# A change to a kernel

A Trainium2 kernel in Tile. Each change is traced through the code before it is run; then its result is given, and at the end why.

## The inputs

From the reference program:

~~~python
kernel_name = 'mk_recurrent_d1_jaxref_r4_57a778'
~~~

The reference program's inputs, by name, type and shape:

~~~text
L0_attn_x: float32 [16, 512, 256]
L0_attn_ln0_w: float32 [256]
L0_attn_ln0_b: float32 [256]
L0_attn_ln1_w: float32 [256]
L0_attn_ln1_b: float32 [256]
L0_attn_ln2_w: float32 [256]
L0_attn_ln2_b: float32 [256]
L0_attn_time_decay: float32 [256]
L0_attn_time_first: float32 [256]
L0_attn_tmk: float32 [256]
L0_attn_tmv: float32 [256]
L0_attn_tmr: float32 [256]
L0_attn_Wk: float32 [256, 256]
L0_attn_Wv: float32 [256, 256]
L0_attn_Wr: float32 [256, 256]
L0_attn_Wo: float32 [256, 256]
L0_attn_cmk: float32 [256]
L0_attn_cmr: float32 [256]
L0_attn_Wfk: float32 [1024, 256]
L0_attn_Wfr: float32 [256, 256]
L0_attn_Wfv: float32 [256, 1024]
L0_ffn_Wg: float32 [256, 8]
L0_ffn_W1: float32 [8, 256, 512]
L0_ffn_W2: float32 [8, 512, 256]
~~~

## The kernel

This version passes the check below.

~~~python
from contextlib import ExitStack
import concourse.bass as bass
import concourse.tile as tile
from concourse import mybir
from concourse.masks import make_identity
from concourse._compat import with_exitstack
F32 = mybir.dt.float32
I32 = mybir.dt.int32
AF = mybir.ActivationFunctionType
ALU = mybir.AluOpType
AX = mybir.AxisListType
PSUM = bass.MemoryType.PSUM
EPS = 1e-5
P = 128
VECS = ["ln1_w", "ln1_b", "ln2_w", "ln2_b", "time_decay", "time_first", "tmk", "tmv", "tmr", "cmk", "cmr"]
@with_exitstack
def rwkv_times_moe_kernel(ctx: ExitStack, tc: tile.TileContext, a, out: bass.AP):
    nc = tc.nc
    x = a["x"]
    B, T, C = x.shape
    E = a["Wg"].shape[1]
    F = a["W1"].shape[2]
    H = a["WfkT"].shape[1]
    NJ = T // P
    NC = C // P
    NF = F // P
    NH = H // P
    NT = B * NJ
    CAP = max(1, B * T // E)
    assert B * E == P and NC == 2 and NF == 4 and NH == 8 and T == 512
    const = ctx.enter_context(tc.tile_pool(name="const", bufs=1))
    work = ctx.enter_context(tc.tile_pool(name="work", bufs=1))
    pp_tr = ctx.enter_context(tc.tile_pool(name="pp_tr", bufs=2, space=PSUM))
    pp_mm = ctx.enter_context(tc.tile_pool(name="pp_mm", bufs=3, space=PSUM))
    pp_ot = ctx.enter_context(tc.tile_pool(name="pp_ot", bufs=2, space=PSUM))
    pp_sm = ctx.enter_context(tc.tile_pool(name="pp_sm", bufs=1, space=PSUM))
    ident = const.tile([P, P], F32, name="ident")
    make_identity(nc, ident)
    eps_t = const.tile([P, 1], F32, name="eps_t")
    nc.vector.memset(eps_t, EPS)
    lag = const.tile([P, P], I32, name="lag")
    nc.gpsimd.iota(lag, [[1, P]], base=0, channel_multiplier=-1)
    same = const.tile([P, P], F32, name="same")
    before = const.tile([P, P], F32, name="before")
    lagm = const.tile([P, P], I32, name="lagm")
    nc.vector.tensor_single_scalar(lagm, lag, E - 1, ALU.bitwise_and)
    nc.vector.tensor_scalar(same, lagm, 0.0, None, ALU.is_equal)
    nc.vector.tensor_scalar(before, lag, 0.0, None, ALU.is_gt)
    nc.vector.tensor_tensor(before, before, same, ALU.mult)
    order = const.tile([P, E], F32, name="order")
    for e in range(E):
        nc.vector.memset(order[:, e : e + 1], float(E - e))
    wg = const.tile([P, NC, E], F32, name="wg")
    nc.sync.dma_start(wg, a["Wg"].rearrange("(c p) e -> p c e", p=P))
    NV = len(VECS)
    rows = const.tile([NV * NC, P], F32, name="rows")
    for i, n in enumerate(VECS):
        nc.scalar.dma_start(rows[i * NC : (i + 1) * NC, :], a[n].rearrange("(c p) -> c p", p=P))
    ln0w = const.tile([P, C], F32, name="ln0w")
    ln0b = const.tile([P, C], F32, name="ln0b")
    nc.scalar.dma_start(ln0w, a["ln0_w"].partition_broadcast(P))
    nc.scalar.dma_start(ln0b, a["ln0_b"].partition_broadcast(P))
    cols = const.tile([P, NV * NC], F32, name="cols")
    ps_c = pp_sm.tile([P, NV * NC], F32, tag="sm", name="ps_c")
    nc.tensor.transpose(ps_c, rows, ident[: NV * NC, : NV * NC])
    nc.vector.tensor_copy(cols, ps_c)
    rest = const.tile([P, NV * NC], F32, name="rest")
    nc.vector.tensor_scalar(rest, cols, -1.0, 1.0, ALU.mult, ALU.add)
    i_td = VECS.index("time_decay") * NC
    wcol = const.tile([P, NC], F32, name="wcol")
    nc.scalar.activation(wcol, cols[:, i_td : i_td + NC], AF.Exp)
    nc.vector.tensor_scalar(wcol, wcol, -1.0, None, ALU.mult)
    def col(name, h, of=cols):
        i = VECS.index(name) * NC + h
        return of[:, i : i + 1]
    def weight(name, n_in, n_out):
        t = const.tile([P, n_in, n_out], F32, name=f"{name}_sb")
        nc.gpsimd.dma_start(t, a[name].rearrange("(c p) o -> p c o", p=P))
        return t
    wk = weight("WkT", NC, C)
    wv = weight("WvT", NC, C)
    wr = weight("WrT", NC, C)
    wo = weight("WoT", NC, C)
    wfk = weight("WfkT", NC, H)
    wfr = weight("WfrT", NC, C)
    wfv = weight("WfvT", NH, C)
    w1 = const.tile([P, E, NC, F], F32, name="w1_sb")
    w2 = const.tile([P, E, NF, C], F32, name="w2_sb")
    for e in range(E):
        nc.gpsimd.dma_start(w1[:, e], a["W1"][e].rearrange("(c p) f -> p c f", p=P))
        nc.gpsimd.dma_start(w2[:, e], a["W2"][e].rearrange("(c p) d -> p c d", p=P))
    mv_all = const.tile([P, NT, 2], F32, name="mv_all")
    rs_all = const.tile([P, NT], F32, name="rs_all")
    prob = const.tile([P, NT, E], F32, name="prob")
    gate = const.tile([P, NT, E], F32, name="gate")
    def load_x(b, name):
        t = work.tile([P, NJ, C], F32, tag="x", bufs=2, name=f"{name}{b}")
        nc.sync.dma_start(t, x[b].rearrange("(j p) c -> p j c", p=P))
        return t
    def ln_stats(src, mv, rs, name):
        st = work.tile([P, NJ, 6], F32, tag="st", bufs=2, name=f"st_{name}")
        for j in range(NJ):
            nc.vector.bn_stats(st[:, j, :], src[:, j, :])
        for j in range(NJ):
            nc.vector.bn_aggr(mv[:, j, :], st[:, j, :])
        sd = work.tile([P, NJ], F32, tag="sd", bufs=2, name=f"sd_{name}")
        nc.scalar.activation(sd, mv[:, :, 1], AF.Sqrt, bias=eps_t)
        nc.vector.reciprocal(rs, sd)
    def normalize(dst, src, mv, rs):
        for j in range(NJ):
            nc.vector.tensor_scalar(
                dst[:, j, :], src[:, j, :], mv[:, j, 0:1], rs[:, j : j + 1], ALU.subtract, ALU.mult
            )
    def transposed(src, h, name):
        ps = pp_tr.tile([P, T], F32, tag="tr", name=f"{name}_{h}")
        for j in range(NJ):
            nc.tensor.transpose(ps[:, j * P : (j + 1) * P], src[:, j, h * P : (h + 1) * P], ident)
        return ps
    def normalized_x(b, xt, name):
        g = slice(b * NJ, (b + 1) * NJ)
        xn = work.tile([P, NJ, C], F32, tag="tok", bufs=2, name=f"xn_{name}{b}")
        normalize(xn, xt, mv_all[:, g, :], rs_all[:, g])
        xnT = work.tile([P, NC, T], F32, tag="xnT", bufs=2, name=f"xnT_{name}{b}")
        for h in range(NC):
            ps = transposed(xn, h, f"xnps_{name}{b}")
            nc.any.tensor_copy(xnT[:, h, :], ps)
        return xn, xnT
    for b in range(B):
        g = slice(b * NJ, (b + 1) * NJ)
        xt = load_x(b, "xa")
        ln_stats(xt, mv_all[:, g, :], rs_all[:, g], f"a{b}")
        _, xnT = normalized_x(b, xt, "a")
        lg = pp_sm.tile([P, NJ, E], F32, tag="sm", name=f"lg{b}")
        for j in range(NJ):
            for h in range(NC):
                nc.tensor.matmul(
                    lg[:, j, :], lhsT=xnT[:, h, j * P : (j + 1) * P], rhs=wg[:, h, :],
                    start=(h == 0), stop=(h == NC - 1),
                )
        nc.vector.tensor_copy(prob.rearrange("p (j b) e -> p j b e", b=B)[:, :, b, :], lg)
    def over_e(t):
        return t[:, :, None].to_broadcast([P, NT, E])
    def route():
        buf = work.tile([P, 4, T], F32, tag="act", bufs=3, name="route_buf")
        red = work.tile([P, NT], F32, tag="red", name="red")
        nc.vector.tensor_reduce(red, prob, AX.X, ALU.max)
        nc.vector.tensor_tensor(prob, prob, over_e(red), ALU.subtract)
        nc.scalar.activation(prob, prob, AF.Exp)
        nc.vector.tensor_reduce(red, prob, AX.X, ALU.add)
        nc.vector.reciprocal(red, red)
        nc.vector.tensor_tensor(prob, prob, over_e(red), ALU.mult)
        pe = buf[:, 0, :]
        ps = pp_tr.tile([P, T], F32, tag="tr", name="ps_pe")
        for j in range(NJ):
            nc.tensor.transpose(ps[:, j * P : (j + 1) * P], prob[:, j * B : (j + 1) * B, :], ident)
        nc.vector.tensor_copy(pe, ps)
        junk = buf[:, 1, :]
        thr = const.tile([P, 1], I32, name="thr")
        nc.vector.memset(thr, 0)
        for bit in range(29, -1, -1):
            cand = work.tile([P, 1], I32, tag="cand", bufs=2, name=f"cand{bit}")
            cnt = work.tile([P, 1], F32, tag="cnt", bufs=2, name=f"cnt{bit}")
            enough = work.tile([P, 1], I32, tag="enough", bufs=2, name=f"enough{bit}")
            nc.vector.tensor_single_scalar(cand, thr, 1 << bit, ALU.bitwise_or)
            nc.vector.tensor_scalar(junk, pe, cand.bitcast(F32), None, ALU.is_ge, ALU.add, accum_out=cnt)
            total = pp_sm.tile([P, 1], F32, tag="sm", name=f"total{bit}")
            nc.tensor.matmul(total, lhsT=same, rhs=cnt, start=True, stop=True)
            nc.vector.tensor_scalar(enough, total, float(CAP), None, ALU.is_ge)
            nc.vector.copy_predicated(thr, enough, cand)
        thr_f = thr.bitcast(F32)
        gt = buf[:, 1, :]
        eq = buf[:, 2, :]
        n_gt = work.tile([P, 1], F32, tag="n_gt", name="n_gt")
        n_eq = work.tile([P, 1], F32, tag="n_eq", name="n_eq")
        nc.vector.tensor_scalar(gt, pe, thr_f, None, ALU.is_gt, ALU.add, accum_out=n_gt)
        nc.vector.tensor_scalar(eq, pe, thr_f, None, ALU.is_equal, ALU.add, accum_out=n_eq)
        room = work.tile([P, 1], F32, tag="room", name="room")
        tot = pp_sm.tile([P, 1], F32, tag="sm", name="tot_gt")
        nc.tensor.matmul(tot, lhsT=same, rhs=n_gt, start=True, stop=True)
        nc.vector.tensor_scalar(room, tot, -1.0, float(CAP), ALU.mult, ALU.add)
        prior = work.tile([P, 1], F32, tag="prior", name="prior")
        tot2 = pp_sm.tile([P, 1], F32, tag="sm", name="tot_eq")
        nc.tensor.matmul(tot2, lhsT=before, rhs=n_eq, start=True, stop=True)
        nc.vector.tensor_copy(prior, tot2)
        rank = buf[:, 3, :]
        nc.vector.tensor_tensor_scan(rank, eq, eq, prior, ALU.add, ALU.max)
        nc.vector.scalar_tensor_tensor(eq, rank, room, eq, ALU.is_le, ALU.mult)
        nc.vector.tensor_tensor(gt, gt, eq, ALU.add)
        sel = buf[:, 2, :].rearrange("p (t e) -> p t e", e=E)
        ps2 = pp_tr.tile([P, T], F32, tag="tr", name="ps_sel")
        for j in range(NJ):
            nc.tensor.transpose(ps2[:, j * P : (j + 1) * P], gt[:, j * P : (j + 1) * P], ident)
        nc.vector.tensor_copy(buf[:, 2, :], ps2)
        anys = work.tile([P, NT], F32, tag="red", name="anys")
        nc.vector.tensor_reduce(anys, sel, AX.X, ALU.max)
        nc.vector.tensor_scalar(anys, anys, -1.0, 1.0, ALU.mult, ALU.add)
        nc.vector.tensor_tensor(sel, sel, over_e(anys), ALU.max)
        score = buf[:, 3, :].rearrange("p (t e) -> p t e", e=E)
        nc.vector.tensor_tensor(score, prob, sel, ALU.mult)
        nc.vector.scalar_tensor_tensor(score, sel, -1.0, score, ALU.add, ALU.add)
        best = work.tile([P, NT], F32, tag="best", name="best")
        nc.vector.tensor_reduce(best, score, AX.X, ALU.max)
        nc.vector.tensor_tensor(sel, score, over_e(best), ALU.is_equal)
        nc.vector.tensor_tensor(sel, sel, order[:, None, :].to_broadcast([P, NT, E]), ALU.mult)
        first = work.tile([P, NT], F32, tag="red", name="first")
        nc.vector.tensor_reduce(first, sel, AX.X, ALU.max)
        nc.vector.tensor_tensor(sel, sel, over_e(first), ALU.is_equal)
        nc.vector.tensor_tensor(gate, sel, over_e(best), ALU.mult)
    def f4(name):
        return work.tile([P, NC, T], F32, tag="f4", bufs=6, name=name)
    def shifted_norm(src, mv, rs, wname, bname, name):
        n = work.tile([P, NJ, C], F32, tag="tok", bufs=2, name=f"n_{name}")
        normalize(n, src, mv, rs)
        hp = work.tile([P, NC, T + 1], F32, tag="hp", bufs=1, name=f"hp_{name}")
        nc.gpsimd.memset(hp[:, :, 0:1], 0.0)
        for h in range(NC):
            ps = transposed(n, h, f"nps_{name}")
            nc.scalar.activation(hp[:, h, 1:], ps, AF.Identity, bias=col(bname, h), scale=col(wname, h))
        return hp
    def mix(hp, tm, name):
        m = f4(f"mix_{name}")
        for h in range(NC):
            nc.scalar.mul(m[:, h, :], hp[:, h, 0:T], col(tm, h, rest))
            nc.vector.scalar_tensor_tensor(
                m[:, h, :], hp[:, h, 1:], col(tm, h), m[:, h, :], ALU.mult, ALU.add
            )
        return m
    def project(w, src, o, name):
        ps = pp_mm.tile([P, T], F32, tag="mm", name=name)
        for h in range(NC):
            nc.tensor.matmul(
                ps, lhsT=w[:, h, o * P : (o + 1) * P], rhs=src[:, h, :], start=(h == 0), stop=(h == NC - 1)
            )
        return ps
    def wkv(kT, vT, h, name):
        k, v = kT[:, h, :], vT[:, h, :]
        w, u = wcol[:, h : h + 1], col("time_first", h)
        def seq(tag, first):
            t = work.tile([P, T + 1], F32, tag=tag, name=f"{tag}_{name}")
            nc.gpsimd.memset(t[:, 0:1], first)
            return t
        pp, aa, bb = seq("pp", -1e38), seq("aa", 0.0), seq("bb", 0.0)
        pp0, aa0, bb0 = pp[:, 0:T], aa[:, 0:T], bb[:, 0:T]
        nc.vector.tensor_tensor_scan(pp[:, 1:], w.to_broadcast([P, T]), k, -1e38, ALU.add, ALU.max)
        ee = work.tile([P, 2, T], F32, tag="ee", bufs=2, name=f"ee_{name}")
        nc.vector.scalar_tensor_tensor(ee[:, 0, :], pp0, w, pp[:, 1:], ALU.add, ALU.subtract)
        nc.vector.tensor_tensor(ee[:, 1, :], k, pp[:, 1:], ALU.subtract)
        nc.scalar.activation(ee, ee, AF.Exp)
        ff = work.tile([P, 2, T], F32, tag="ee", bufs=2, name=f"ff_{name}")
        nc.vector.scalar_tensor_tensor(ff[:, 1, :], k, u, pp0, ALU.add, ALU.max)
        nc.vector.tensor_tensor(ff[:, 0, :], pp0, ff[:, 1, :], ALU.subtract)
        nc.vector.scalar_tensor_tensor(ff[:, 1, :], k, u, ff[:, 1, :], ALU.add, ALU.subtract)
        nc.scalar.activation(ff, ff, AF.Exp)
        ev = pp0
        nc.gpsimd.tensor_tensor(ev, ee[:, 1, :], v, ALU.mult)
        nc.vector.tensor_tensor_scan(bb[:, 1:], ee[:, 0, :], ee[:, 1, :], 0.0, ALU.mult, ALU.add)
        nc.vector.tensor_tensor_scan(aa[:, 1:], ee[:, 0, :], ev, 0.0, ALU.mult, ALU.add)
        nc.gpsimd.tensor_tensor(v, ff[:, 1, :], v, ALU.mult)
        nc.vector.tensor_tensor(bb0, ff[:, 0, :], bb0, ALU.mult)
        nc.vector.tensor_tensor(bb0, bb0, ff[:, 1, :], ALU.add)
        nc.vector.tensor_tensor(aa0, ff[:, 0, :], aa0, ALU.mult)
        nc.vector.tensor_tensor(v, v, aa0, ALU.add)
        nc.vector.reciprocal(bb0, bb0)
        nc.vector.tensor_tensor(v, v, bb0, ALU.mult)
    def token_major(lhsT_of, w, n, j, ps, jj):
        for c in range(n):
            nc.tensor.matmul(
                ps[:, jj, :], lhsT=lhsT_of(c, j), rhs=w[:, c, :], start=(c == 0), stop=(c == n - 1)
            )
    def recurrent(b):
        xt = load_x(b, "xc")
        xn, xnT = normalized_x(b, xt, "c")
        mv = work.tile([P, 3, NJ, 2], F32, tag="mv", bufs=2, name=f"mv{b}")
        rs = work.tile([P, 3, NJ], F32, tag="rs", bufs=2, name=f"rs{b}")
        ln_stats(xn, mv[:, 0], rs[:, 0], f"c{b}_0")
        x0 = work.tile([P, NJ, C], F32, tag="x0", bufs=2, name=f"x0_{b}")
        normalize(x0, xn, mv[:, 0], rs[:, 0])
        nc.gpsimd.tensor_tensor(x0, x0, ln0w[:, None, :].to_broadcast([P, NJ, C]), ALU.mult)
        nc.gpsimd.tensor_tensor(x0, x0, ln0b[:, None, :].to_broadcast([P, NJ, C]), ALU.add)
        ln_stats(x0, mv[:, 1], rs[:, 1], f"c{b}_1")
        hp = shifted_norm(x0, mv[:, 1], rs[:, 1], "ln1_w", "ln1_b", f"1_{b}")
        xk = mix(hp, "tmk", f"k{b}")
        kT = f4(f"kT{b}")
        for o in range(NC):
            nc.scalar.copy(kT[:, o, :], project(wk, xk, o, f"k_{b}_{o}"))
        xv = mix(hp, "tmv", f"v{b}")
        vT = f4(f"vT{b}")
        for o in range(NC):
            nc.vector.tensor_copy(vT[:, o, :], project(wv, xv, o, f"v_{b}_{o}"))
        xr = mix(hp, "tmr", f"r{b}")
        srT = f4(f"srT{b}")
        for o in range(NC):
            nc.scalar.activation(srT[:, o, :], project(wr, xr, o, f"r_{b}_{o}"), AF.Sigmoid)
        for h in range(NC):
            wkv(kT, vT, h, f"{b}_{h}")
        nc.gpsimd.tensor_tensor(vT, vT, srT, ALU.mult)
        for j0 in range(0, NJ, 2):
            ps = pp_ot.tile([P, 2, C], F32, tag="ot", name=f"o_{b}_{j0}")
            for jj in range(2):
                token_major(lambda c, j: vT[:, c, j * P : (j + 1) * P], wo, NC, j0 + jj, ps, jj)
            nc.vector.tensor_tensor(x0[:, j0 : j0 + 2, :], x0[:, j0 : j0 + 2, :], ps, ALU.add)
        ln_stats(x0, mv[:, 2], rs[:, 2], f"c{b}_2")
        hp2 = shifted_norm(x0, mv[:, 2], rs[:, 2], "ln2_w", "ln2_b", f"2_{b}")
        xk2 = mix(hp2, "cmk", f"k2{b}")
        xr2 = mix(hp2, "cmr", f"r2{b}")
        kf = []
        for q in range(NH // 4):
            t = work.tile([P, 4, T], F32, tag="act", bufs=3, name=f"kf{b}_{q}")
            for o in range(4):
                nc.scalar.activation(t[:, o, :], project(wfk, xk2, q * 4 + o, f"f_{b}_{q}_{o}"), AF.Relu)
            nc.gpsimd.tensor_tensor(t, t, t, ALU.mult)
            kf.append(t)
        for j0 in range(0, NJ, 2):
            psr = pp_ot.tile([P, 2, C], F32, tag="ot", name=f"fr_{b}_{j0}")
            for jj in range(2):
                token_major(lambda c, j: xr2[:, c, j * P : (j + 1) * P], wfr, NC, j0 + jj, psr, jj)
            fr = work.tile([P, 2, C], F32, tag="fr", bufs=2, name=f"frs_{b}_{j0}")
            nc.scalar.activation(fr, psr, AF.Sigmoid)
            psv = pp_ot.tile([P, 2, C], F32, tag="ot", name=f"kv_{b}_{j0}")
            for jj in range(2):
                token_major(lambda c, j: kf[c // 4][:, c % 4, j * P : (j + 1) * P], wfv, NH, j0 + jj, psv, jj)
            nc.vector.tensor_tensor(fr, fr, psv, ALU.mult)
            nc.vector.tensor_tensor(x0[:, j0 : j0 + 2, :], x0[:, j0 : j0 + 2, :], fr, ALU.add)
        return xt, xnT, x0
    def experts(b, xt, xnT, s):
        acc = work.tile([P, NJ, C], F32, tag="acc", bufs=1, name=f"acc{b}")
        for e in range(E):
            act = work.tile([P, NF, T], F32, tag="act", bufs=3, name=f"act{b}_{e}")
            for f in range(NF):
                nc.scalar.activation(act[:, f, :], project(w1[:, e], xnT, f, f"h_{b}_{e}_{f}"), AF.Gelu)
            for j0 in range(0, NJ, 2):
                ps = pp_ot.tile([P, 2, C], F32, tag="ot", name=f"y_{b}_{e}_{j0}")
                for jj in range(2):
                    token_major(lambda c, j: act[:, c, j * P : (j + 1) * P], w2[:, e], NF, j0 + jj, ps, jj)
                for jj in range(2):
                    j = j0 + jj
                    gt = gate[:, j * B + b, e : e + 1]
                    if e == 0:
                        nc.vector.tensor_scalar(acc[:, j, :], ps[:, jj, :], gt, None, ALU.mult)
                    else:
                        nc.vector.scalar_tensor_tensor(
                            acc[:, j, :], ps[:, jj, :], gt, acc[:, j, :], ALU.mult, ALU.add
                        )
        nc.scalar.activation(acc, acc, AF.Silu)
        nc.gpsimd.tensor_tensor(s, s, acc, ALU.mult)
        nc.gpsimd.tensor_tensor(s, s, xt, ALU.add)
        nc.sync.dma_start(out[b].rearrange("(j p) c -> p j c", p=P), s)
    route()
    ready = recurrent(0)
    for b in range(B):
        nxt = recurrent(b + 1) if b + 1 < B else None
        experts(b, *ready)
        ready = nxt
_OUTS = [((16, 512, 256), "float32")]
_TRANSPOSED = ["Wk", "Wv", "Wr", "Wo", "Wfk", "Wfr", "Wfv"]
_PLAIN = ["x", "ln0_w", "ln0_b"] + VECS
def kernel(**inputs):
    import numpy as _np
    import concourse.bacc as _bacc
    import concourse.tile as _tile
    from concourse import mybir as _mybir
    from concourse.bass_utils import run_bass_kernel_spmd as _run
    given = {n: _np.asarray(inputs[f"L0_attn_{n}"]) for n in _PLAIN}
    given |= {f"{n}T": _np.asarray(inputs[f"L0_attn_{n}"]).T for n in _TRANSPOSED}
    given |= {n: _np.asarray(inputs[f"L0_ffn_{n}"]) for n in ("Wg", "W1", "W2")}
    nc = _bacc.Bacc("TRN2", target_bir_lowering=False, num_devices=1)
    arrays, args = {}, {}
    for name, v in given.items():
        v = _np.ascontiguousarray(v)
        arrays[f"in_{name}_dram"] = v
        args[name] = nc.dram_tensor(f"in_{name}_dram", v.shape, _mybir.dt.from_np(v.dtype), kind="ExternalInput").ap()
    outs = []
    for i, (shape, dtype) in enumerate(_OUTS):
        dt = _mybir.dt.from_np(_np.dtype(dtype))
        outs.append(nc.dram_tensor(f"out_{i}_dram", shape, dt, kind="ExternalOutput").ap())
    with _tile.TileContext(nc) as tc:
        rwkv_times_moe_kernel(tc, args, outs[0])
    r = _run(nc, [arrays], core_ids=[0])
    return r.results[0]["out_0_dram"]
~~~

## The check

Each version is built for the chip and then run in the instruction-level simulator with its race detector on. The run must end, and the outputs must be finite and agree with the reference within bounds. A version can fail by a data race, a semaphore race, a deadlock, NaN or inf, wrong values, a read of memory that it has not written, or a refusal by the build. The simulator fills memory that was never written with NaN and refuses most reads of bytes that still belong to an earlier tile. Tile gives a tile its slot at its first write; tiles of one tag take their slots in the order in which the code first writes them, while other ready work may be reordered; a deadlock over slots is found when the kernel is built.

## Change 1, to the kernel above

~~~diff
--- before.py
+++ after.py
@@ -125,7 +125,7 @@
             ps = transposed(xn, h, f"xnps_{name}{b}")
             nc.any.tensor_copy(xnT[:, h, :], ps)
         return xn, xnT
-    for b in range(B):
+    def logits(b):
         g = slice(b * NJ, (b + 1) * NJ)
         xt = load_x(b, "xa")
         ln_stats(xt, mv_all[:, g, :], rs_all[:, g], f"a{b}")
@@ -167,6 +167,8 @@
             nc.tensor.matmul(total, lhsT=same, rhs=cnt, start=True, stop=True)
             nc.vector.tensor_scalar(enough, total, float(CAP), None, ALU.is_ge)
             nc.vector.copy_predicated(thr, enough, cand)
+            if bit % 2 == 0:
+                yield
         thr_f = thr.bitcast(F32)
         gt = buf[:, 1, :]
         eq = buf[:, 2, :]
@@ -267,7 +269,7 @@
             nc.tensor.matmul(
                 ps[:, jj, :], lhsT=lhsT_of(c, j), rhs=w[:, c, :], start=(c == 0), stop=(c == n - 1)
             )
-    def recurrent(b):
+    def recurrent(b, done):
         xt = load_x(b, "xc")
         xn, xnT = normalized_x(b, xt, "c")
         mv = work.tile([P, 3, NJ, 2], F32, tag="mv", bufs=2, name=f"mv{b}")
@@ -279,6 +281,7 @@
         nc.gpsimd.tensor_tensor(x0, x0, ln0b[:, None, :].to_broadcast([P, NJ, C]), ALU.add)
         ln_stats(x0, mv[:, 1], rs[:, 1], f"c{b}_1")
         hp = shifted_norm(x0, mv[:, 1], rs[:, 1], "ln1_w", "ln1_b", f"1_{b}")
+        yield
         xk = mix(hp, "tmk", f"k{b}")
         kT = f4(f"kT{b}")
         for o in range(NC):
@@ -291,8 +294,10 @@
         srT = f4(f"srT{b}")
         for o in range(NC):
             nc.scalar.activation(srT[:, o, :], project(wr, xr, o, f"r_{b}_{o}"), AF.Sigmoid)
+        yield
         for h in range(NC):
             wkv(kT, vT, h, f"{b}_{h}")
+            yield
         nc.gpsimd.tensor_tensor(vT, vT, srT, ALU.mult)
         for j0 in range(0, NJ, 2):
             ps = pp_ot.tile([P, 2, C], F32, tag="ot", name=f"o_{b}_{j0}")
@@ -301,6 +306,7 @@
             nc.vector.tensor_tensor(x0[:, j0 : j0 + 2, :], x0[:, j0 : j0 + 2, :], ps, ALU.add)
         ln_stats(x0, mv[:, 2], rs[:, 2], f"c{b}_2")
         hp2 = shifted_norm(x0, mv[:, 2], rs[:, 2], "ln2_w", "ln2_b", f"2_{b}")
+        yield
         xk2 = mix(hp2, "cmk", f"k2{b}")
         xr2 = mix(hp2, "cmr", f"r2{b}")
         kf = []
@@ -310,6 +316,7 @@
                 nc.scalar.activation(t[:, o, :], project(wfk, xk2, q * 4 + o, f"f_{b}_{q}_{o}"), AF.Relu)
             nc.gpsimd.tensor_tensor(t, t, t, ALU.mult)
             kf.append(t)
+        yield
         for j0 in range(0, NJ, 2):
             psr = pp_ot.tile([P, 2, C], F32, tag="ot", name=f"fr_{b}_{j0}")
             for jj in range(2):
@@ -321,7 +328,7 @@
                 token_major(lambda c, j: kf[c // 4][:, c % 4, j * P : (j + 1) * P], wfv, NH, j0 + jj, psv, jj)
             nc.vector.tensor_tensor(fr, fr, psv, ALU.mult)
             nc.vector.tensor_tensor(x0[:, j0 : j0 + 2, :], x0[:, j0 : j0 + 2, :], fr, ALU.add)
-        return xt, xnT, x0
+        done[b] = xt, xnT, x0
     def experts(b, xt, xnT, s):
         acc = work.tile([P, NJ, C], F32, tag="acc", bufs=1, name=f"acc{b}")
         for e in range(E):
@@ -341,16 +348,26 @@
                         nc.vector.scalar_tensor_tensor(
                             acc[:, j, :], ps[:, jj, :], gt, acc[:, j, :], ALU.mult, ALU.add
                         )
+            yield
         nc.scalar.activation(acc, acc, AF.Silu)
         nc.gpsimd.tensor_tensor(s, s, acc, ALU.mult)
         nc.gpsimd.tensor_tensor(s, s, xt, ALU.add)
         nc.sync.dma_start(out[b].rearrange("(j p) c -> p j c", p=P), s)
-    route()
-    ready = recurrent(0)
+    def together(main, other):
+        for _ in main:
+            next(other, None)
+        for _ in other:
+            pass
+    def in_turn(*gens):
+        for g in gens:
+            yield from g
+    done = {}
     for b in range(B):
-        nxt = recurrent(b + 1) if b + 1 < B else None
-        experts(b, *ready)
-        ready = nxt
+        logits(b)
+    together(route(), in_turn(recurrent(0, done), recurrent(1, done)))
+    for b in range(B):
+        other = recurrent(b + 1, done) if 1 <= b < B - 1 else iter(())
+        together(experts(b, *done.pop(b)), other)
 _OUTS = [((16, 512, 256), "float32")]
 _TRANSPOSED = ["Wk", "Wv", "Wr", "Wo", "Wfk", "Wfr", "Wfv"]
 _PLAIN = ["x", "ln0_w", "ln0_b"] + VECS
~~~

### Trace

Step 1. Hunks in order.
- `logits(b)`: the routing-logits loop becomes a function; tags "x", "st", "sd", "tok", "xnT", "tr", "sm".
- `route`: yields after even bits, while `route_buf` (tag "act", 3 slots) and `thr` are held.
- `recurrent(b, done)`: yields after hp, after srT, after each of two `wkv`, after hp2 and after kf; the result goes to `done[b]`.
- `experts`: a yield after each `e`, with `acc` held.
- Driver: `together`, `in_turn`, all logits first, then route beside recurrent(0) and recurrent(1), then experts(b) beside recurrent(b+1) for b from 1 to 14.

Step 2. Python form. `yield` appears only in the nested `route`, `recurrent`, `experts` and `in_turn`, so `rwkv_times_moe_kernel` stays an ordinary function under its decorator. `logits` has no yield, so `logits(b)` emits instructions when called. Every generator is consumed: `together` drains main with `for _ in main`, then `other` with the second loop. `next(other, None)` tolerates exhaustion. No generator is left half run.

Step 3. Which sequence is emitted first? B = 16 from the output shape, E = 8, NJ = 4. Route runs bits 29 and 28 and yields; the bits 28, 26, ..., 0 give 15 yields. recurrent(0) has 6 yields. The seventh `next` runs its tail, sets `done[0]`, and enters recurrent(1) up to its first yield. recurrent(1) yields at calls 7 to 12 and ends at call 13. Calls 14 and 15 find nothing. After bit 0 the rest of route runs and writes `gate`. Both `done[0]` and `done[1]` exist before the loop.

Step 4. Loop trips. b=0: `other` is `iter(())`, and experts(0) pops `done[0]`. b=1: recurrent(2) is made, and `done.pop(1)` finds its entry. b=2 pops `done[2]`, set during b=1. b=14 makes recurrent(15). b=15 fails `b < B - 1`, so only experts runs. Every index from 0 to 15 is computed once and popped once. Is `done[b+1]` always complete? experts gives 8 yields and recurrent needs 7 `next` calls; the drain covers any rest.

Step 5. Tag "act", 3 slots, first phase. `route_buf` is first written by `nc.vector.tensor_copy(pe, ps)`, before any yield, and lives to the end of route. kf0_0 and kf0_1 fill the other two slots at call 6. The last readers of kf0 are the `token_major(... wfv ...)` calls in call 7. kf1_0 is first written in call 12. Could it wait for something behind it? With slots from a free pool, it takes a kf0 slot whose readers were all emitted earlier. If the slot instead came by rotation, it would wait for route_buf, whose remaining users need cand, cnt, enough, sm, tr, red, n_gt, n_eq, room, prior and best. The first five have no unfinished recurrent(1) tile ahead of them that depends on kf1: the last "tr" tile of recurrent(1) is in hp2, call 11. Neither reading closes a cycle on the printed lines.

Step 6. "act" in the steady phase, b=1. e=0 to e=4 use one act tile each while recurrent reaches hp2. After e=5, kf2_0 and kf2_1 are written: with act1_5 still draining, that makes 3. e=6 needs a third live slot beside the two kf; act1_5 is released by its own matmuls against `w2[:, 5]`, emitted earlier, which need only "ot" slots. The "ot" readers of e=5 need `acc` and `gate`, both present. After e=6, call 7 reads both kf tiles and frees them. e=7 then has space. Peak live is 3 of 3, with no tile waiting on a later one.

Step 7. Tags carried from recurrent to experts: "x", "xnT", "x0", two slots each. After the first phase, xc0 and xc1 occupy both. Does anything ask for a third? experts(0) allocates none of these; its end releases index 0, with `nc.sync.dma_start(out[b]...)` reading s. recurrent(2) begins only after e=0 of experts(1), so all uses of index 0 are earlier in the emission order. This is exactly why `1 <= b` excludes b=0. At b=14, the live indices are 14 and 15. The count stays at 2.

Step 8. Tags held within recurrent across the new yields. hp (1 slot) crosses the first yield; the other generator is route or experts, and neither uses "hp". f4 (6): xk, kT, xv, vT, xr, srT fill six; the two cm mixes come when xk, xv and xr are finished. xr2 crosses the kf yield, again with no other f4 user. "mv" and "rs" cross yields with 2 slots and at most one live recurrent. pp, aa, bb and ee open and close between yields. "tok", "st" and "sd" are used only within a segment, and nobody else writes them in these phases.

Step 9. One-slot tags on the other side. `acc` (1) crosses experts yields, and recurrent has no "acc". `red` is finished before route's first yield; `anys` and `first` come after the last. "cand", "cnt" and "enough" belong to route alone. "sm" has one bank: recurrent never uses it, so total{bit} alternates only with its own `is_ge` reader.

Step 10. PSUM. Tags sum to 2+3+2+1 = 8 banks, unchanged. No yield stands inside `project`, `token_major` or a loop filling an "ot" tile, so no accumulation group is split. Within one "ot" bank, jj=0 finishes before jj=1 starts; the Trainium skill's PSUM page says the first matmul of a group clears bits over the bank and not data, so the jj=0 sums survive. In "tr", nothing accumulates. Engine order within a bank rests on dependencies Tile tracks, since every access goes through a pool tile.

Step 11. Values and first reads. Does recurrent read something route writes? It reads mv_all and rs_all, written by logits for every b before `together`, plus weights and columns. It does not touch prob or gate. Route overwrites prob after all 16 `logits` copies. `gate` is read first by experts(0), after route ended. The `gt` names in route and experts are separate locals. The lambdas over vT, kf and act are called before their names can change, and generator locals are private to each instance.

Step 12. Same-engine neighbours. Between `copy_predicated(thr, ...)` and the next `bitwise_or` reading thr, Vector work from recurrent may now stand. Does anything hold hidden state across it? The counts leave through `accum_out=cnt` in the same instruction, and scans take seeds from operands. Each dependency goes through a tile, which Tile orders. All operands start at partition 0, so the different-quadrant hang has no occasion.

Step 13. Space: no tag, shape or `bufs` changed, so the pools keep their sizes. No new operand or instruction form appears.

Step 14. Weighing. The change only permutes emission order, and every tag's live count stays within its slots in that order. The riskiest new access is the first write of kf1_0 while route_buf is held; the wfv `token_major` reads in recurrent(0)'s tail, emitted before recurrent(1) starts, close it. The forecast is a pass, with a slot deadlock as the residual risk.

Verdict before the run: it passes the check (chance of passing: 93 in 100).

### Result

The version passed the check.

## Why change 1 passed

A near version deadlocked:

~~~text
DeadlockException: Deadlock detected!
Tile xa7_835 (needed by I-836, InstDMACopy from kernel.py::98) is waiting for a slot of tag 'x' of pool 'work' (bufs=2); all of that tag's slots are held by xc0_203, xc1_763.
Tile hp_1_2_2185 (needed by I-2186, InstMemset from kernel.py::220) is waiting for a slot of tag 'hp' of pool 'work' (bufs=1); all of that tag's slots are held by hp_2_1_1127.
Tile pp_2_1_2384 (needed by I-2385, InstMemset from kernel.py::245) is waiting for a slot of tag 'pp' of pool 'work' (bufs=1); all of that tag's slots are held by pp_2_0_2319.
[cut]
~~~

From that version to this one:

~~~diff
--- before.py
+++ after.py
@@ -142,7 +142,4 @@
         return t[:, :, None].to_broadcast([P, NT, E])
     def route():
-        for b in range(B):
-            logits(b)
-            yield
         buf = work.tile([P, 4, T], F32, tag="act", bufs=3, name="route_buf")
         red = work.tile([P, NT], F32, tag="red", name="red")
@@ -171,5 +168,5 @@
             nc.vector.tensor_scalar(enough, total, float(CAP), None, ALU.is_ge)
             nc.vector.copy_predicated(thr, enough, cand)
-            if bit % 4 == 0:
+            if bit % 2 == 0:
                 yield
         thr_f = thr.bitcast(F32)
@@ -366,4 +363,6 @@
             yield from g
     done = {}
+    for b in range(B):
+        logits(b)
     together(route(), in_turn(recurrent(0, done), recurrent(1, done)))
     for b in range(B):
~~~

The place most exposed is tag "x", two slots. `xc0` and `xc1` stay live until `experts(0)` and `experts(1)` run `nc.gpsimd.tensor_tensor(s, s, xt, ALU.add)`. Both need `gate`, which `route` writes only after every batch's logits are in `prob`. No logits tile may therefore still want an "x" slot once `xc1` has one. The loop `for b in range(B): logits(b)` ahead of `together(route(), ...)` ensures this: all sixteen `xa` tiles get their slots before `xc0` does.

In the near version, hunk 1's removed lines ran `logits(b)` and a `yield` inside `route`. The seventh `next`, after `logits(6)`, ends `recurrent(0)` and enters `recurrent(1)`, which takes `xc1`. Then `logits(7)` asks for `xa7`. The message says exactly this: `xa7_835` waits, with the slots held by `xc0_203, xc1_763`. The circle is xa7, prob, gate, experts(0), release of xc0, xa7. The "hp" and "pp" waits listed for recurrent(2) are likely downstream. The slot counts come from the code, and the holders from the message.

On a chip. No chip run of this version is shown, and a pass in the simulator leaves that open.

The trace in hindsight. The forecast was right. Step 7 decided it, with step 2: `xc0` and `xc1` fill "x", and nothing asks for a third slot before index 0 is released. The case for `xa` was left implicit: no step says that logits tiles share that tag at the moment of risk, and step 14 ranks `kf1_0` as riskiest although the near run broke on "x".

Step 7 is false in "This is exactly why `1 <= b` excludes b=0": at b=0 the expression would be `recurrent(1, done)`, already emitted beside `route`, so the guard first of all prevents a repeat.

Recounted and correct: 15 route yields, 6 recurrent yields, an end at call 13, 8 banks. The pass settles the "act" doubt of steps 5 and 6 at build time.

To carry over. When generators are interleaved, list for each shared tag the tiles kept live until a late consumer, and check that everything this consumer depends on gets its slots of that tag before those tiles fill it.
